# A change to a kernel

A Trainium2 kernel in Tile for eight cores. Each change is traced through the code before it is run; then its result is given, and at the end why.

## The inputs

From the reference program:

~~~python
kernel_name = 'mk_seq_postln_d1_jaxref_r8_9f6494'
_drawn_inputs = setup_float32
def setup_float32(seed: int=0):
    np.random.seed(seed)
    _w = jnp.asarray
    def _L0_attn_setup():
        import jax, jax.numpy as jnp
        import numpy as np
        import math
        DIM = 128
        NUM_HEADS = 16
        HEAD_DIM = DIM // NUM_HEADS
        BATCH = 4
        SEQ = 512
        def _feature_map(x, R):
            x = x / math.sqrt(HEAD_DIM)
            proj = jnp.einsum('bhnd,dm->bhnm', x, R)
            sq_norm = jnp.sum(x * x, axis=-1, keepdims=True)
            return jnp.exp(proj - 0.5 * sq_norm)
        key = jax.random.key(0)
        ks = jax.random.split(key, 10)
        s = 1.0 / math.sqrt(DIM)
        return {'x': jax.random.normal(ks[0], (BATCH, SEQ, DIM), dtype=jnp.float32), 'Wq': jax.random.normal(ks[1], (DIM, DIM), dtype=jnp.float32) * s, 'bq': jax.random.normal(ks[2], (DIM,), dtype=jnp.float32) * 0.01, 'Wk': jax.random.normal(ks[3], (DIM, DIM), dtype=jnp.float32) * s, 'bk': jax.random.normal(ks[4], (DIM,), dtype=jnp.float32) * 0.01, 'Wv': jax.random.normal(ks[5], (DIM, DIM), dtype=jnp.float32) * s, 'bv': jax.random.normal(ks[6], (DIM,), dtype=jnp.float32) * 0.01, 'Wo': jax.random.normal(ks[7], (DIM, DIM), dtype=jnp.float32) * s, 'bo': jax.random.normal(ks[8], (DIM,), dtype=jnp.float32) * 0.01, 'R': jax.random.normal(ks[9], (HEAD_DIM, HEAD_DIM), dtype=jnp.float32) * 0.4}
    _L0_attn_in = _L0_attn_setup()
    def _L0_ffn_setup():
        import jax, jax.numpy as jnp
        import numpy as np
        E, H, I, K = (8, 128, 256, 2)
        B, S = (4, 256)
        key = jax.random.key(0)
        k1, k2, k3, k4 = jax.random.split(key, 4)
        x = jax.random.normal(k1, (B, S, H), dtype=jnp.float32)
        router_w = jax.random.uniform(k2, (E, H), dtype=jnp.float32, minval=-1.0, maxval=1.0) / np.sqrt(H).astype(np.float32)
        w13 = jax.random.normal(k3, (E, H, 2 * I), dtype=jnp.float32) * 0.02
        w2 = jax.random.normal(k4, (E, I, H), dtype=jnp.float32) * 0.02
        return {'x': x, 'router_w': router_w, 'w13': w13, 'w2': w2}
    _L0_ffn_in = _L0_ffn_setup()
    _d = {'L0_attn_x': _L0_attn_in['x'], 'L0_attn_Wq': _L0_attn_in['Wq'], 'L0_attn_bq': _L0_attn_in['bq'], 'L0_attn_Wk': _L0_attn_in['Wk'], 'L0_attn_bk': _L0_attn_in['bk'], 'L0_attn_Wv': _L0_attn_in['Wv'], 'L0_attn_bv': _L0_attn_in['bv'], 'L0_attn_Wo': _L0_attn_in['Wo'], 'L0_attn_bo': _L0_attn_in['bo'], 'L0_attn_R': _L0_attn_in['R'], 'L0_ffn_router_w': _L0_ffn_in['router_w'], 'L0_ffn_w13': _L0_ffn_in['w13'], 'L0_ffn_w2': _L0_ffn_in['w2']}
    _x0 = _d['L0_attn_x']
    _d['L0_attn_x'] = jax.random.normal(jax.random.fold_in(jax.random.key(0), 1), (32, 256, 128), dtype=_x0.dtype)
    del _x0
    return _d
def setup_float32(seed=0):
    import zlib
    import numpy as np
    out = dict(_drawn_inputs(seed))
    spreads = {}
    factors = {'L0_attn_bq': 8.0,
     'L0_attn_bk': 8.0,
     'L0_attn_bo': 8.0,
     'L0_ffn_router_w': 8.0,
     'L0_ffn_w13': 8.0,
     'L0_ffn_w2': 8.0}
    for name, (base, spread) in spreads.items():
        noise = np.random.default_rng([zlib.crc32(name.encode()), seed]).standard_normal(out[name].shape)
        drawn = base * np.exp(spread * noise) if base else spread * noise
        out[name] = jnp.asarray(drawn.astype(out[name].dtype))
    for name, factor in factors.items():
        out[name] = (out[name] * factor).astype(out[name].dtype)
    return out
def setup_inputs():
    return {k: jnp.asarray(v).astype(jnp.bfloat16) for k, v in setup_float32(0).items()}
~~~

## The kernel

This version passes the check below.

~~~python
import concourse.bass as bass
from concourse import mybir
from concourse.libnrt import (
    PhysicalAddress,
    get_dma_mask_from_physical,
    logical_to_physical_core_id,
)
F32 = mybir.dt.float32
BF16 = mybir.dt.bfloat16
F16 = mybir.dt.float16
ACT = mybir.ActivationFunctionType
ALU = mybir.AluOpType
AX = mybir.AxisListType
ET = mybir.EngineType
P = 128
NCORES = 8
E = 8
NB = 4
BT = 256
NH = 2
HT = 512
def input_shard_spec():
    return {"L0_attn_x": (("core_a", "core_b", "hbm"), None, None)}
class Sched:
    HOP = {"PE": 0.20, "ACT": 0.17, "DVE": 0.16, "POOL": 0.10, "SP": 1.9, "GD": 1.9, "OUT": 0.1}
    SELF = {"PE": 0.0, "ACT": 0.10, "DVE": 0.13, "POOL": 0.10, "SP": 1.9, "GD": 1.9, "OUT": 0.0}
    def __init__(self, slots):
        self.ops, self.T, self.ps, self.free = [], {}, {}, {t: [0.0] * n for t, n in slots.items()}
    def psum(self, key, pool, shape, dtype, tag, name):
        self.ps[key] = (pool, shape, dtype, tag, name)
    def op(self, eng, cost, fn, r=(), w=(), prio=0.0, lat=None):
        self.ops.append((eng, cost, fn, tuple(r), tuple(w), prio, lat))
    def run(self):
        ops = self.ops
        n = len(ops)
        deps = [set() for _ in range(n)]
        lw, rd, touch = {}, {}, {}
        for i, (eng, cost, fn, r, w, prio, lat) in enumerate(ops):
            for k in r:
                if k in lw:
                    deps[i].add(lw[k])
            for k in w:
                if k in lw:
                    deps[i].add(lw[k])
                deps[i] |= rd.get(k, set())
            for k in r:
                rd.setdefault(k, set()).add(i)
            for k in w:
                lw[k], rd[k] = i, set()
            for k in set(r) | set(w):
                if k in self.ps:
                    touch.setdefault(k, []).append(i)
            deps[i].discard(i)
        left = {k: len(v) for k, v in touch.items()}
        slot_of = {}
        done, fin = set(), {}
        efree = {}
        pend = list(range(n))
        while pend:
            cands = []
            for i in pend:
                if not deps[i] <= done:
                    continue
                eng, cost, fn, r, w, prio, lat = ops[i]
                t = efree.get(eng, 0.0)
                for d in deps[i]:
                    de, dl = ops[d][0], ops[d][6]
                    t = max(t, fin[d] + (dl if dl is not None else (self.SELF[eng] if de == eng else self.HOP[de])))
                ok = True
                for k in set(r) | set(w):
                    if k in self.ps and k not in slot_of:
                        fl = self.free[self.ps[k][3]]
                        if not fl:
                            ok = False
                        else:
                            t = max(t, min(fl))
                if ok:
                    cands.append((t, prio, i))
            assert cands, "no op can run"
            tmin = min(c[0] for c in cands)
            e0 = ops[min(cands)[2]][0]
            best = min(
                (c for c in cands if ops[c[2]][0] == e0 and c[0] <= tmin + 0.06), key=lambda c: (c[1], c[0], c[2])
            )
            t, prio, i = best
            eng, cost, fn, r, w, prio, lat = ops[i]
            for k in set(r) | set(w):
                if k in self.ps:
                    if k not in slot_of:
                        pool, shape, dtype, tag, name = self.ps[k]
                        fl = self.free[tag]
                        fl.remove(min(fl))
                        slot_of[k] = tag
                        self.T[k] = pool.tile(shape, dtype, name=name, tag=tag)
            fn()
            fin[i] = t + cost
            efree[eng] = t + cost
            done.add(i)
            pend.remove(i)
            for k in set(r) | set(w):
                if k in self.ps:
                    left[k] -= 1
                    if left[k] == 0:
                        self.free[slot_of[k]].append(fin[i] + self.HOP[eng])
        return max(fin.values())
def kernel(tc, ins, outs):
    nc = tc.nc
    groups = [list(range(NCORES))]
    with (
        tc.sbuf_pool(name="const", bufs=1) as const,
        tc.tile_pool(name="dram", bufs=NB, space=bass.MemoryType.DRAM) as dram,
        tc.psum_pool(name="psa", bufs=3) as psa,
        tc.psum_pool(name="psm", bufs=3) as psm,
        tc.psum_pool(name="psy", bufs=2) as psy,
    ):
        gath = const.tile([P, NCORES, 8, P], BF16, name="gath")
        with tc.collective(replica_groups=groups, shared_outs=[gath[:]], sems=NB) as cc:
            body(tc, nc, ins, outs[0], const, dram, psa, psm, psy, gath, cc)
def body(tc, nc, ins, out, const, dram, psa, psm, psy, gath, cc):
    x = ins["L0_attn_x"]
    S = Sched({"at": 3, "mm": 3, "py": 2})
    op, T = S.op, S.T
    pools = {"at": psa, "mm": psm, "py": psy}
    cnt = [0]
    def sb(shape, dtype, name):
        cnt[0] += 1
        return const.tile(shape, dtype, name="%s_%d" % (name, cnt[0]))
    def ps(key, shape, dtype, tag, name):
        S.psum(key, pools[tag], shape, dtype, tag, name)
    def mm(o, l, r, start, stop):
        nc.tensor.matmul(o, lhsT=l, rhs=r, start=start, stop=stop, skip_group_check=True)
    def flat(ap):
        return ap.rearrange("p t n -> p (t n)")
    ob = sb([P, 8, P], BF16, "ob")
    xt = sb([P, NB, 2, P], BF16, "xt")
    wraw = sb([P, 4, P], BF16, "wraw")
    rsb = sb([P, 8], BF16, "rsb")
    bqk = sb([P, 2], BF16, "bqk")
    brow = sb([1, 2, 4, P], BF16, "brow")
    rwraw = sb([E, P], BF16, "rwraw")
    w13 = sb([P, E, 512], BF16, "w13")
    w2 = sb([P, E, 2, P], BF16, "w2")
    ones = sb([P, HT], BF16, "ones")
    ident = sb([P, P], BF16, "ident")
    mask = sb([P, 16, 8], F16, "mask")
    mhalf = sb([P, 4], F32, "mhalf")
    eps = sb([P, 2], F32, "eps")
    id16 = sb([P, P], F16, "id16")
    idc = sb([P, P], BF16, "idc")
    negm = sb([P, P], F16, "negm")
    rblk = sb([P, P], F16, "rblk")
    rs = sb([P, 8], F32, "rs")
    bq32 = sb([P, 1], F32, "bq32")
    wT = sb([P, 3, P], BF16, "wT")
    woc = sb([P, P], F16, "woc")
    boc = sb([1, P], F16, "boc")
    nmean = sb([P, 2], F32, "nmean")
    rwT = sb([P, E], BF16, "rwT")
    xT = sb([P, NH, 4, P], BF16, "xT")
    qp = sb([P, NH, HT], BF16, "qp")
    kvb = sb([P, NB, P], F16, "kvb")
    x1T = sb([P, NH, 4, P], F16, "x1T")
    wbc = sb([P, NH, E, HT], F16, "wbc")
    maskf = mask[:].rearrange("p a b -> p (a b)")
    def load(key, o, i, pr, cost=0.36, lat=1.7):
        op("SP", cost, lambda: nc.sync.dma_start(out=o, in_=i), w=[key], prio=pr, lat=lat)
    def gload(key, o, i, pr):
        op("POOL", 0.5, lambda: nc.gpsimd.dma_start(out=o, in_=i), w=[key], prio=pr, lat=1.9)
    def xin(h):
        return xt[:, 2 * h : 2 * h + 2], x[2 * h : 2 * h + 2].rearrange("b (p j) d -> p b j d", j=2)
    load("xt0", *xin(0), 0)
    for i, k in enumerate(["Wk", "Wq"]):
        load("wraw%d" % i, wraw[:, i, :], ins["L0_attn_" + k][:, :], 1 + i)
    load("xt1", *xin(1), 3)
    for i, k in enumerate(["Wv", "Wo"]):
        load("wraw%d" % (i + 2), wraw[:, i + 2, :], ins["L0_attn_" + k][:, :], 4 + i)
    for e in range(0, E, 2):
        load("w13%d" % (e // 2), w13[:, e : e + 2], ins["L0_ffn_w13"][e : e + 2].rearrange("e h i -> h e i"), 10 + e, 0.8)
    for e in range(0, E, 4):
        load("w2%d" % (e // 4), w2[:, e : e + 4], ins["L0_ffn_w2"][e : e + 4].rearrange("e (b p) h -> p e b h", p=P), 20 + e, 1.5)
    op("POOL", 0.2, lambda: nc.gpsimd.memset(ones[:], 1.0), w=["ones"], prio=-9)
    op("POOL", 0.24, lambda: nc.gpsimd.affine_select(
        out=ident[:], in_=ones[:, 0:P], pattern=[[-1, P]], base=0, channel_multiplier=1,
        compare_op=ALU.is_equal, fill=0.0), r=["ones"], w=["ident"], prio=-8)
    op("POOL", 0.05, lambda: (nc.gpsimd.memset(eps[:, 0:1], 1e-8), nc.gpsimd.memset(eps[:, 1:2], 1e-5)), w=["eps"], prio=-8)
    gload("bk", bqk[:, 0:1], ins["L0_attn_bk"][:].unsqueeze(1), -7)
    gload("rsb", rsb[:], ins["L0_attn_R"][:, :].partition_broadcast(16), -6)
    op("POOL", 0.35, lambda: nc.gpsimd.affine_select(
        out=mask[:], in_=ones[:, 0:P].rearrange("p (a b) -> p a b", b=8), pattern=[[-8, 16], [0, 8]],
        base=0, channel_multiplier=1, compare_op=ALU.is_ge, fill=0.0), r=["ones"], w=["mask"], prio=-5)
    op("POOL", 0.35, lambda: nc.gpsimd.affine_select(
        out=mask[:], in_=mask[:], pattern=[[8, 16], [0, 8]],
        base=7, channel_multiplier=-1, compare_op=ALU.is_ge, fill=0.0), r=["mask"], w=["mask"], prio=-4.5)
    gload("bq", bqk[:, 1:2], ins["L0_attn_bq"][:].unsqueeze(1), -5.5)
    for i, k in enumerate(["bv", "bo"]):
        gload(k, brow[0:1, i], ins["L0_attn_" + k][:].partition_broadcast(4).unsqueeze(0), -3 + i)
    gload("rw", rwraw[:], ins["L0_ffn_router_w"][:, :], -1)
    op("POOL", 0.05, lambda: nc.gpsimd.memset(mhalf[:], -0.5), w=["mhalf"], prio=-0.5)
    op("ACT", 1.28, lambda: nc.scalar.preload_act_table_set("natural_log_exp_and_others"), w=["tab"], prio=-9)
    op("DVE", 0.1, lambda: nc.vector.tensor_copy(id16[:], ident[:]), r=["ident"], w=["id16"], prio=9)
    op("DVE", 0.1, lambda: nc.vector.tensor_scalar(out=idc[:], in0=ident[:], scalar1=-1.0 / P, scalar2=None, op0=ALU.add),
       r=["ident"], w=["idc"], prio=9)
    op("DVE", 0.1, lambda: nc.vector.tensor_scalar(
        out=negm[:], in0=maskf, scalar1=-0.0625, scalar2=None, op0=ALU.mult), r=["mask"], w=["negm"], prio=8)
    op("DVE", 0.07, lambda: nc.vector.tensor_scalar(
        out=rs[:], in0=rsb[:], scalar1=float(8.0 ** -0.5), scalar2=None, op0=ALU.mult), r=["rsb"], w=["rs"], prio=8)
    op("DVE", 0.2, lambda: nc.vector.tensor_tensor(
        out=rblk[:].rearrange("p (a b) -> p a b", b=8), in0=mask[:],
        in1=rs[:].unsqueeze(1).to_broadcast([P, 16, 8]), op=ALU.mult), r=["rs", "mask"], w=["rblk"], prio=8)
    op("DVE", 0.07, lambda: nc.vector.tensor_copy(bq32[:], bqk[:, 1:2]), r=["bq"], w=["bq32"], prio=8)
    def wtr(i, eng, pr):
        k = "psw%d" % i
        ps(k, [P, P], BF16, "mm", "psw")
        op("PE", 0.07, lambda: nc.tensor.transpose(T[k][:], wraw[:, i, :], ident[:]), r=["wraw%d" % i, "ident"], w=[k], prio=pr)
        if i < 3 and eng == "ACT":
            op("ACT", 0.16, lambda: nc.scalar.activation(out=wT[:, i, :], in_=T[k][:], func=ACT.Copy), r=[k], w=["wT%d" % i], prio=pr)
        elif i < 3:
            op("DVE", 0.13, lambda: nc.vector.tensor_copy(wT[:, i, :], T[k][:]), r=[k], w=["wT%d" % i], prio=pr)
        else:
            op("DVE", 0.2, lambda: nc.vector.tensor_reduce(out=nmean[:, 0:1], in_=T[k][:], op=ALU.add, axis=AX.X), r=[k], w=["nm0"], prio=pr)
            op("DVE", 0.07, lambda: nc.vector.tensor_scalar(out=nmean[:, 0:1], in0=nmean[:, 0:1], scalar1=-1.0 / P, scalar2=None, op0=ALU.mult),
               r=["nm0"], w=["nm0"], prio=pr)
            op("DVE", 0.2, lambda: nc.vector.tensor_scalar(out=woc[:], in0=T[k][:], scalar1=nmean[:, 0:1], scalar2=None, op0=ALU.add),
               r=[k, "nm0"], w=["woc"], prio=pr)
    wtr(0, "ACT", 10)
    wtr(1, "ACT", 10.1)
    wtr(2, "ACT", 22)
    wtr(3, "DVE", 60)
    op("DVE", 0.2, lambda: nc.vector.tensor_reduce(out=nmean[0:1, 1:2], in_=brow[0:1, 1, 0], op=ALU.add, axis=AX.X), r=["bo"], w=["nm1"], prio=60)
    op("DVE", 0.07, lambda: nc.vector.tensor_scalar(out=nmean[0:1, 1:2], in0=nmean[0:1, 1:2], scalar1=-1.0 / P, scalar2=None, op0=ALU.mult),
       r=["nm1"], w=["nm1"], prio=60)
    op("DVE", 0.1, lambda: nc.vector.tensor_scalar(out=boc[:], in0=brow[0:1, 1, 0], scalar1=nmean[0:1, 1:2], scalar2=None, op0=ALU.add),
       r=["nm1", "bo"], w=["boc"], prio=60)
    def attn(h):
        pr = 2.0 * h
        tg = "at" if h == 0 else "mm"
        K = lambda s: "%s%d" % (s, h)
        xTf = flat(xT[:, h])
        b0 = 2 * h
        ps(K("px"), [P, 4, P], BF16, "at", "px")
        def f():
            for t in range(4):
                nc.tensor.transpose(T[K("px")][:, t, :], xt[:, b0 + t // 2, t % 2, :], ident[:])
        op("PE", 0.3, f, r=[K("xt"), "ident"], w=[K("px")], prio=pr)
        op("DVE", 0.33, lambda: nc.vector.tensor_copy(xT[:, h], T[K("px")][:]), r=[K("px")], w=[K("xT")], prio=pr)
        hat = sb([P, 2, HT], F16, "hat")
        sq = sb([P, 2, HT], F16, "sq")
        ps(K("pk"), [P, HT], F32, tg, "pk")
        op("PE", 0.3, lambda: mm(T[K("pk")][:], wT[:, 0, :], xTf, True, True), r=["wT0", K("xT")], w=[K("pk")], prio=11 + pr)
        op("ACT", 0.57, lambda: nc.scalar.activation(out=hat[:, 0], in_=T[K("pk")][:], func=ACT.Identity, bias=bqk[:, 0:1]),
           r=[K("pk"), "bk"], w=[K("hk")], prio=11 + pr)
        op("DVE", 0.335, lambda: nc.vector.tensor_tensor(out=sq[:, 0], in0=hat[:, 0], in1=hat[:, 0], op=ALU.mult), r=[K("hk")], w=[K("sk")], prio=11 + pr)
        ps(K("pq"), [P, HT], F32, tg, "pq")
        op("PE", 0.3, lambda: mm(T[K("pq")][:], wT[:, 1, :], xTf, True, True), r=["wT1", K("xT")], w=[K("pq")], prio=12 + pr)
        op("DVE", 0.66, lambda: nc.vector.tensor_scalar(out=hat[:, 1], in0=T[K("pq")][:], scalar1=bq32[:, 0:1], scalar2=None, op0=ALU.add),
           r=[K("pq"), "bq32"], w=[K("hq")], prio=12 + pr)
        op("DVE", 0.335, lambda: nc.vector.tensor_tensor(out=sq[:, 1], in0=hat[:, 1], in1=hat[:, 1], op=ALU.mult), r=[K("hq")], w=[K("sq")], prio=13 + pr)
        v = sb([P, 4, P], F16, "v")
        ps(K("pv"), [P, 4, P], F32, tg, "pv")
        op("PE", 0.25, lambda: mm(flat(T[K("pv")][:]), ones[0:1, 0:P], flat(brow[0:1, 0]), True, False), r=["ones", "bv"], w=[K("pv")], prio=21 + pr)
        def f():
            for t in range(4):
                mm(T[K("pv")][:, t], xT[:, h, t], wT[:, 2, :], False, t == 3)
        op("PE", 0.27, f, r=["wT2", K("xT")], w=[K("pv")], prio=22 + pr)
        op("DVE", 0.6, lambda: nc.vector.tensor_copy(v[:], T[K("pv")][:]), r=[K("pv")], w=[K("v")], prio=22 + pr)
        kp = sb([P, 4, P], F16, "kp")
        ps(K("pka"), [P, 4, P], F32, tg, "pka")
        def f():
            for t in range(4):
                mm(T[K("pka")][:, t], hat[:, 0, t * P : (t + 1) * P], rblk[:], t == 0, False)
        op("PE", 0.27, f, r=[K("hk"), "rblk"], w=[K("pka")], prio=30 + pr)
        def f():
            for t in range(4):
                mm(T[K("pka")][:, t], sq[:, 0, t * P : (t + 1) * P], negm[:], False, t == 3)
        op("PE", 0.27, f, r=[K("sk"), "negm"], w=[K("pka")], prio=30 + pr)
        op("ACT", 0.48, lambda: nc.scalar.activation(out=kp[:], in_=T[K("pka")][:], func=ACT.Exp), r=[K("pka"), "tab"], w=[K("kp")], prio=30 + pr)
        ps(K("pqa"), [P, HT], F32, tg, "pqa")
        op("PE", 0.25, lambda: mm(T[K("pqa")][:], rblk[:], hat[:, 1], True, False), r=[K("hq"), "rblk"], w=[K("pqa")], prio=31 + pr)
        op("PE", 0.25, lambda: mm(T[K("pqa")][:], negm[:], sq[:, 1], False, True), r=[K("sq"), "negm"], w=[K("pqa")], prio=31 + pr)
        op("ACT", 0.48, lambda: nc.scalar.activation(out=qp[:, h], in_=T[K("pqa")][:], func=ACT.Exp), r=[K("pqa"), "tab"], w=[K("qp")], prio=31 + pr)
        ps(K("pkv"), [P, 2, P], F32, tg, "pkv")
        def f():
            for t in range(4):
                mm(T[K("pkv")][:, t // 2], kp[:, t], v[:, t], t == 0, t == 3)
        op("PE", 0.27, f, r=[K("kp"), K("v")], w=[K("pkv")], prio=40 + pr)
        op("DVE", 0.335, lambda: nc.vector.tensor_tensor(
            out=kvb[:, b0 : b0 + 2], in0=T[K("pkv")][:], in1=maskf.unsqueeze(1).to_broadcast([P, 2, P]), op=ALU.mult),
           r=[K("pkv"), "mask"], w=[K("kvb")], prio=40 + pr)
        lz = sb([P, HT], F32, "lz")
        zb = sb([P, HT], F32, "zb")
        ps(K("pz"), [P, HT], F32, tg, "pz")
        op("PE", 0.25, lambda: mm(T[K("pz")][:], maskf, qp[:, h], True, True), r=[K("qp"), "mask"], w=[K("pz")], prio=41 + pr)
        op("ACT", 0.57, lambda: nc.scalar.activation(out=lz[:], in_=T[K("pz")][:], func=ACT.Ln, bias=eps[:, 0:1]),
           r=[K("pz"), "tab", "eps"], w=[K("lz")], prio=41 + pr)
        op("ACT", 0.45, lambda: nc.scalar.activation(out=zb[:], in_=lz[:], func=ACT.Exp, scale=-1.0), r=[K("lz"), "tab"], w=[K("zb")], prio=41 + pr)
        onT = sb([P, HT], F16, "onT")
        ps(K("po"), [P, 2, BT], F32, "at", "po")
        def f():
            for j in range(2):
                mm(T[K("po")][:, j], kvb[:, b0 + j], qp[:, h, j * BT : (j + 1) * BT], j == 0, j == 1)
        op("PE", 0.27, f, r=[K("kvb"), K("qp")], w=[K("po")], prio=50 + pr)
        op("DVE", 0.6, lambda: nc.vector.tensor_tensor(out=onT[:], in0=flat(T[K("po")][:]), in1=zb[:], op=ALU.mult), r=[K("po"), K("zb")], w=[K("onT")], prio=50 + pr)
        ps(K("pr"), [P, HT], F32, "at", "pr")
        def f():
            mm(T[K("pr")][:], boc[0:1, :], ones[0:1, :], True, False)
            mm(T[K("pr")][:], idc[:], xTf, False, False)
        op("PE", 0.5, f, r=["boc", "ones", "idc", K("xT")], w=[K("pr")], prio=60 + pr)
        op("PE", 0.25, lambda: mm(T[K("pr")][:], woc[:], onT[:], False, True), r=["woc", K("onT")], w=[K("pr")], prio=60 + pr)
        rsq = sb([P, HT], BF16, "rsq")
        op("ACT", 0.48, lambda: nc.scalar.activation(out=rsq[:], in_=T[K("pr")][:], func=ACT.Square, scale=float(P ** -0.5)), r=[K("pr")], w=[K("rsq")], prio=61 + pr)
        ps(K("pss"), [P, HT], F32, "at", "pss")
        op("PE", 0.25, lambda: mm(T[K("pss")][:], ones[:, 0:P], rsq[:], True, True), r=[K("rsq"), "ones"], w=[K("pss")], prio=61 + pr)
        lv = sb([P, HT], F32, "lv")
        rstd = sb([P, HT], F32, "rstdb")
        op("ACT", 0.57, lambda: nc.scalar.activation(out=lv[:], in_=T[K("pss")][:], func=ACT.Ln, bias=eps[:, 1:2]), r=[K("pss"), "tab", "eps"], w=[K("lv")], prio=62 + pr)
        op("ACT", 0.45, lambda: nc.scalar.activation(out=rstd[:], in_=lv[:], func=ACT.Exp, scale=-0.5), r=[K("lv"), "tab"], w=[K("rstd")], prio=62 + pr)
        op("DVE", 0.6, lambda: nc.vector.tensor_tensor(out=flat(x1T[:, h]), in0=T[K("pr")][:], in1=rstd[:], op=ALU.mult), r=[K("pr"), K("rstd")], w=[K("x1T")], prio=62 + pr)
        if h == 0:
            ps("prw", [P, E], BF16, "mm", "prw")
            op("PE", 0.05, lambda: nc.tensor.transpose(T["prw"][:], rwraw[:], ident[0:E, 0:E]), r=["rw", "ident"], w=["prw"], prio=59)
            op("DVE", 0.07, lambda: nc.vector.tensor_copy(rwT[:], T["prw"][:]), r=["prw"], w=["rwT"], prio=59)
        ps(K("pl"), [P, 4, E], F32, "at", "pl")
        def f():
            for t in range(4):
                mm(T[K("pl")][:, t], x1T[:, h, t], rwT[:], t == 0, t == 3)
        op("PE", 0.12, f, r=[K("x1T"), "rwT"], w=[K("pl")], prio=70 + pr)
        s48 = [P, 4, E]
        rp = 70 + pr
        lg, m8, sh, pe, sel, pm, gate = (sb(s48, F32 if nm != "gate" else F16, nm) for nm in ("lg", "m8", "sh", "pe", "sel", "pm", "gate"))
        ws, zs = sb([P, 4], F32, "ws"), sb([P, 4], F32, "zs")
        op("DVE", 0.1, lambda: nc.vector.tensor_copy(lg[:], T[K("pl")][:]), r=[K("pl")], w=[K("lg")], prio=rp)
        def f():
            for t in range(4):
                nc.vector.max(m8[:, t], lg[:, t])
        op("DVE", 0.31, f, r=[K("lg")], w=[K("m8")], prio=rp)
        op("DVE", 0.1, lambda: nc.vector.tensor_tensor(out=sh[:], in0=lg[:], in1=m8[:, :, 0:1].to_broadcast(s48), op=ALU.subtract), r=[K("m8"), K("lg")], w=[K("sh")], prio=rp)
        if h == 0:
            op("ACT", 0.12, lambda: nc.scalar.activation(out=pe[:], in_=sh[:], func=ACT.Exp), r=[K("sh"), "tab"], w=[K("pe")], prio=rp)
        else:
            th, den = sb(s48, F32, "th"), sb(s48, F32, "den")
            op("ACT", 0.12, lambda: nc.scalar.activation(out=th[:], in_=sh[:], func=ACT.Tanh, scale=0.5), r=[K("sh"), "tab2"], w=[K("th")], prio=rp)
            op("DVE", 0.1, lambda: nc.vector.tensor_scalar(out=den[:], in0=th[:], scalar1=-1.0, scalar2=1.0, op0=ALU.mult, op1=ALU.add), r=[K("th")], w=[K("den")], prio=rp)
            op("DVE", 0.27, lambda: nc.vector.reciprocal(den[:], den[:]), r=[K("den")], w=[K("den")], prio=rp)
            op("DVE", 0.1, lambda: nc.vector.scalar_tensor_tensor(out=pe[:], in0=th[:], scalar=1.0, in1=den[:], op0=ALU.add, op1=ALU.mult), r=[K("den"), K("th")], w=[K("pe")], prio=rp)
        op("DVE", 0.1, lambda: nc.vector.tensor_tensor(out=sel[:], in0=lg[:], in1=m8[:, :, 1:2].to_broadcast(s48), op=ALU.is_ge), r=[K("m8"), K("lg")], w=[K("sel")], prio=rp + 0.1)
        op("DVE", 0.1, lambda: nc.vector.tensor_tensor(out=pm[:], in0=pe[:], in1=sel[:], op=ALU.mult), r=[K("pe"), K("sel")], w=[K("pm")], prio=rp)
        op("DVE", 0.1, lambda: nc.vector.tensor_reduce(out=zs[:], in_=pe[:], op=ALU.add, axis=AX.X), r=[K("pe")], w=[K("zs")], prio=rp)
        op("DVE", 0.1, lambda: nc.vector.tensor_reduce(out=ws[:], in_=pm[:], op=ALU.add, axis=AX.X), r=[K("pm")], w=[K("ws")], prio=rp)
        op("DVE", 0.07, lambda: nc.vector.scalar_tensor_tensor(out=ws[:], in0=zs[:], scalar=1e-6, in1=ws[:], op0=ALU.mult, op1=ALU.add), r=[K("ws"), K("zs")], w=[K("ws")], prio=rp)
        op("DVE", 0.1, lambda: nc.vector.reciprocal(ws[:], ws[:]), r=[K("ws")], w=[K("ws")], prio=rp)
        op("DVE", 0.1, lambda: nc.vector.tensor_tensor(out=gate[:], in0=pm[:], in1=ws[:].unsqueeze(2).to_broadcast(s48), op=ALU.mult), r=[K("pm"), K("ws")], w=[K("gate")], prio=rp)
        gT = sb([E, HT], F16, "gT")
        ps(K("pg"), [E, 4, P], F16, "at", "pg")
        def f():
            for t in range(4):
                nc.tensor.transpose(T[K("pg")][:, t], gate[:, t], id16[:])
        op("PE", 0.27, f, r=[K("gate"), "id16"], w=[K("pg")], prio=71 + pr)
        op("ACT", 0.48, lambda: nc.scalar.activation(out=gT[:], in_=flat(T[K("pg")][:]), func=ACT.Copy), r=[K("pg")], w=[K("gT")], prio=71 + pr)
        gd = dram.tile([E, HT], F16, name="gd")
        op("SP", 0.36, lambda: nc.sync.dma_start(out=gd[:], in_=gT[:]), r=[K("gT")], w=[K("gd")], prio=71, lat=1.9)
        lo = LOCAL if h == 0 else 0
        op("SP", 0.36, lambda: nc.sync.dma_start(out=wbc[:, h, lo:], in_=gd[lo:].partition_broadcast(P)), r=[K("gd")], w=[K("wbc")], prio=71, lat=2.8)
        return gate
    LOCAL = 3
    gates = [attn(0), attn(1)]
    op("ACT", 1.28, lambda: nc.scalar.preload_act_table_set("silu_and_others"), r=["rstd0", "rstd1", "pe0"], w=["tab", "tab2"], prio=72)
    def moe(h, e):
        i = h * E + e
        pr = 100 + 10.0 * i
        K = lambda s: "%s_%d_%d" % (s, h, e)
        sil = sb([P, 2, HT], BF16, "sil")
        x1f = flat(x1T[:, h])
        def gate_k(k):
            key = K("pg%d" % k)
            ps(key, [P, HT], F32, "mm", "pgate")
            op("PE", 0.26, lambda: mm(T[key][:], w13[:, e, k * P : (k + 1) * P], x1f, True, True), r=["x1T%d" % h, "w13%d" % (e // 2)], w=[key], prio=pr + k)
            op("ACT", 0.48, lambda: nc.scalar.activation(out=sil[:, k], in_=T[key][:], func=ACT.Silu), r=[key, "tab2"], w=[K("sil%d" % k)], prio=pr + k)
        for k in range(2):
            gate_k(k)
        xg = sb([P, HT], F16, "xg")
        if h == 0 and e < LOCAL:
            key = K("pw")
            ps(key, [P, 4, P], F32, "at", "pw")
            def f():
                for t in range(4):
                    mm(T[key][:, t], gates[h][:, t, e : e + 1].to_broadcast([P, P]), id16[:], t == 0, t == 3)
            op("PE", 0.27, f, r=["gate%d" % h, "id16"], w=[key], prio=pr + 20)
            op("DVE", 0.6, lambda: nc.vector.tensor_tensor(out=xg[:], in0=flat(T[key][:]), in1=x1f, op=ALU.mult), r=[key, "x1T%d" % h], w=[K("xg")], prio=pr + 20)
        else:
            op("POOL", 1.11, lambda: nc.gpsimd.tensor_tensor(out=xg[:], in0=wbc[:, h, e], in1=x1f, op=ALU.mult), r=["wbc%d" % h, "x1T%d" % h], w=[K("xg")], prio=pr + 20)
        hh = sb([P, 2, HT], BF16, "h")
        def up_k(k):
            key = K("pu%d" % k)
            ps(key, [P, HT], F32, "at", "pup")
            op("PE", 0.26, lambda: mm(T[key][:], w13[:, e, 256 + k * P : 256 + (k + 1) * P], xg[:], True, True),
               r=[K("xg"), K("sil%d" % k)], w=[key], prio=pr + 25 + k)
            op("DVE", 0.6, lambda: nc.vector.tensor_tensor(out=hh[:, k], in0=T[key][:], in1=sil[:, k], op=ALU.mult), r=[key, K("sil%d" % k)], w=[K("h%d" % k)], prio=pr + 25 + k)
        for k in range(2):
            up_k(k)
        yk = "py%d" % h
        if e == 0:
            ps(yk, [P, 4, P], F32, "py", "py")
            def f():
                for t in range(4):
                    mm(T[yk][:, t], x1T[:, h, t], id16[:], t == 0, False)
            op("PE", 0.27, f, r=["x1T%d" % h, "id16"], w=[yk], prio=pr + 35)
        for k in range(2):
            def f(k=k):
                for t in range(4):
                    mm(T[yk][:, t], hh[:, k, t * P : (t + 1) * P], w2[:, e, k], False, e == E - 1 and k == 1 and t == 3)
            op("PE", 0.27, f, r=[K("h%d" % k), "w2%d" % (e // 4)], w=[yk], prio=pr + 35 + k)
    def ln2(b):
        h, j = b // 2, 2 * (b % 2)
        K = lambda s: "%s_o%d" % (s, b)
        yk = "py%d" % h
        py = lambda: T[yk]
        sta, mv = sb([P, 2, 6], F32, "sta"), sb([P, 2, 2], F32, "mv")
        ve, rstd, nb = sb([P, 2], F32, "ve"), sb([P, 2], F32, "rstd"), sb([P, 2], F32, "nb")
        pr = 90 + b if h == 1 else 90
        def f():
            for t in range(2):
                nc.vector.bn_stats(sta[:, t], py()[:, j + t])
        op("DVE", 0.4, f, r=[yk], w=[K("sta")], prio=pr)
        def f():
            for t in range(2):
                nc.vector.bn_aggr(mv[:, t], sta[:, t])
        op("DVE", 0.2, f, r=[K("sta")], w=[K("mv")], prio=pr)
        op("POOL", 0.18, lambda: nc.gpsimd.tensor_scalar(out=ve[:].unsqueeze(2), in0=mv[:, :, 1:2], scalar1=1e-5, scalar2=None, op0=ALU.add), r=[K("mv")], w=[K("ve")], prio=pr)
        op("POOL", 0.67, lambda: nc.gpsimd.tensor_tensor(out=rstd[:], in0=ve[:], in1=mhalf[:, 0:2], op=ALU.pow), r=[K("ve"), "mhalf"], w=[K("rstd")], prio=pr)
        op("DVE", 0.07, lambda: nc.vector.scalar_tensor_tensor(out=nb[:], in0=mv[:, :, 0], scalar=-1.0, in1=rstd[:], op0=ALU.mult, op1=ALU.mult), r=[K("mv"), K("rstd")], w=[K("nb")], prio=pr)
        def f():
            for t in range(2):
                nc.scalar.activation(
                    out=ob[:, 2 * b + t], in_=py()[:, j + t], func=ACT.Identity,
                    bias=nb[:, t : t + 1], scale=rstd[:, t : t + 1],
                )
        op("ACT", 0.7, f, r=[yk, K("nb"), K("rstd")], w=[K("ob")], prio=pr)
        op("OUT", 0.1, lambda: m_send(b), r=[K("ob")], w=[K("out")], prio=pr)
    def m_send(b):
        for arm in tc.SwitchCoreId([mybir.EngineType.Pool, mybir.EngineType.SP]):
            rank = arm.logical % NCORES
            base = arm.logical - rank
            phys = [
                logical_to_physical_core_id(base + r, arm.node_id_4, trn_type="TRN2")
                for r in range(NCORES)
            ]
            masks = [get_dma_mask_from_physical(phys[r], phys[0]) for r in range(1, NCORES)]
            if rank == 0:
                cc.wait_entry_barrier(synchronizes=[gath[:]])
                nc.sync.dma_start(
                    out=out[b].rearrange("(p j) d -> p j d", j=2), in_=ob[:, 2 * b : 2 * b + 2]
                )
                cc.wait_inc(cc.sems[b], sum(bin(m).count("1") for m in masks), acquire=[gath[:]])
                nc.sync.dma_start(
                    out=out[b + 4 :: 4].rearrange("r (p j) d -> p r (j d)", j=2),
                    in_=gath[:, 1:, 2 * b : 2 * b + 2].rearrange("p r j d -> p r (j d)"),
                )
            else:
                pa = PhysicalAddress.from_phys(phys[0], node_id=arm.node_id_4)
                cc.remote_dma(
                    gath[:, rank, 2 * b : 2 * b + 2],
                    ob[:, 2 * b : 2 * b + 2],
                    remote_sem=cc.sems[b],
                    pid=pa.pnc,
                    routing_id=pa.rid,
                    dma_engine_mask=masks[rank - 1],
                )
    for h in range(NH):
        for e in range(E):
            moe(h, e)
        for b in (2 * h, 2 * h + 1):
            ln2(b)
    with tc.manual_schedule(engines={ET.PE, ET.Activation, ET.DVE, ET.Pool, ET.SP}):
        S.run()
~~~

## The check

Each version is built for the chip and then run in the instruction-level simulator with its race detector on. The run must end, and the outputs must be finite and agree with the reference within bounds. A version can fail by a data race, a semaphore race, a deadlock, NaN or inf, wrong values, a read of memory that it has not written, or a refusal by the build. The simulator fills memory that was never written with NaN and refuses most reads of bytes that still belong to an earlier tile. Tile gives a tile its slot at its first write; tiles of one tag take their slots in the order in which the code first writes them, while other ready work may be reordered; a deadlock over slots is found when the kernel is built.

## Change 1, to the kernel above

~~~diff
--- before.py
+++ after.py
@@ -25,6 +25,7 @@
     HOP = {"PE": 0.20, "ACT": 0.17, "DVE": 0.16, "POOL": 0.10, "SP": 1.9, "GD": 1.9, "OUT": 0.1}
     SELF = {"PE": 0.0, "ACT": 0.10, "DVE": 0.13, "POOL": 0.10, "SP": 1.9, "GD": 1.9, "OUT": 0.0}
     def __init__(self, slots):
+        self.filler, self.fill_end = None, 0.0
         self.ops, self.T, self.ps, self.free = [], {}, {}, {t: [0.0] * n for t, n in slots.items()}
     def psum(self, key, pool, shape, dtype, tag, name):
         self.ps[key] = (pool, shape, dtype, tag, name)
@@ -92,6 +93,11 @@
                         fl.remove(min(fl))
                         slot_of[k] = tag
                         self.T[k] = pool.tile(shape, dtype, name=name, tag=tag)
+            if eng == "PE" and self.filler is not None and t < self.fill_end:
+                gap = t - efree.get(eng, 0.0) - 0.1
+                while gap > 0.3:
+                    self.filler()
+                    gap -= 0.32
             fn()
             fin[i] = t + cost
             efree[eng] = t + cost
@@ -110,15 +116,15 @@
         tc.sbuf_pool(name="const", bufs=1) as const,
         tc.tile_pool(name="dram", bufs=NB, space=bass.MemoryType.DRAM) as dram,
         tc.psum_pool(name="psa", bufs=3) as psa,
-        tc.psum_pool(name="psm", bufs=3) as psm,
-        tc.psum_pool(name="psy", bufs=2) as psy,
+        tc.psum_pool(name="psm", bufs=2) as psm,
+        tc.psum_pool(name="psy", bufs=3) as psy,
     ):
         gath = const.tile([P, NCORES, 8, P], BF16, name="gath")
         with tc.collective(replica_groups=groups, shared_outs=[gath[:]], sems=NB) as cc:
             body(tc, nc, ins, outs[0], const, dram, psa, psm, psy, gath, cc)
 def body(tc, nc, ins, out, const, dram, psa, psm, psy, gath, cc):
     x = ins["L0_attn_x"]
-    S = Sched({"at": 3, "mm": 3, "py": 2})
+    S = Sched({"at": 3, "mm": 2, "py": 3})
     op, T = S.op, S.T
     pools = {"at": psa, "mm": psm, "py": psy}
     cnt = [0]
@@ -150,7 +156,8 @@
     negm = sb([P, P], F16, "negm")
     rblk = sb([P, P], F16, "rblk")
     rs = sb([P, 8], F32, "rs")
-    bq32 = sb([P, 1], F32, "bq32")
+    tmp1 = sb([P, 1], F32, "tmp1")
+    bk32 = sb([P, 1], F32, "bk32")
     wT = sb([P, 3, P], BF16, "wT")
     woc = sb([P, P], F16, "woc")
     boc = sb([1, P], F16, "boc")
@@ -169,33 +176,34 @@
     def xin(h):
         return xt[:, 2 * h : 2 * h + 2], x[2 * h : 2 * h + 2].rearrange("b (p j) d -> p b j d", j=2)
     load("xt0", *xin(0), 0)
-    for i, k in enumerate(["Wk", "Wq"]):
-        load("wraw%d" % i, wraw[:, i, :], ins["L0_attn_" + k][:, :], 1 + i)
-    load("xt1", *xin(1), 3)
-    for i, k in enumerate(["Wv", "Wo"]):
-        load("wraw%d" % (i + 2), wraw[:, i + 2, :], ins["L0_attn_" + k][:, :], 4 + i)
-    for e in range(0, E, 2):
-        load("w13%d" % (e // 2), w13[:, e : e + 2], ins["L0_ffn_w13"][e : e + 2].rearrange("e h i -> h e i"), 10 + e, 0.8)
-    for e in range(0, E, 4):
-        load("w2%d" % (e // 4), w2[:, e : e + 4], ins["L0_ffn_w2"][e : e + 4].rearrange("e (b p) h -> p e b h", p=P), 20 + e, 1.5)
-    op("POOL", 0.2, lambda: nc.gpsimd.memset(ones[:], 1.0), w=["ones"], prio=-9)
+    load("wraw1", wraw[:, 1, :], ins["L0_attn_Wq"][:, :], 1)
+    load("wraw0", wraw[:, 0, :], ins["L0_attn_Wk"][:, :], 2)
+    load("bq", bqk[:, 1:2], ins["L0_attn_bq"][:].unsqueeze(1), 3)
+    load("bk", bqk[:, 0:1], ins["L0_attn_bk"][:].unsqueeze(1), 4)
+    load("wraw2", wraw[:, 2, :], ins["L0_attn_Wv"][:, :], 5)
+    load("xt1", *xin(1), 6)
+    load("wraw3", wraw[:, 3, :], ins["L0_attn_Wo"][:, :], 7)
+    op("DVE", 0.2, lambda: nc.vector.memset(ones[:], 1.0), w=["ones"], prio=-9)
     op("POOL", 0.24, lambda: nc.gpsimd.affine_select(
         out=ident[:], in_=ones[:, 0:P], pattern=[[-1, P]], base=0, channel_multiplier=1,
         compare_op=ALU.is_equal, fill=0.0), r=["ones"], w=["ident"], prio=-8)
-    op("POOL", 0.05, lambda: (nc.gpsimd.memset(eps[:, 0:1], 1e-8), nc.gpsimd.memset(eps[:, 1:2], 1e-5)), w=["eps"], prio=-8)
-    gload("bk", bqk[:, 0:1], ins["L0_attn_bk"][:].unsqueeze(1), -7)
-    gload("rsb", rsb[:], ins["L0_attn_R"][:, :].partition_broadcast(16), -6)
+    op("POOL", 0.05, lambda: (nc.gpsimd.memset(eps[:, 0:1], 1e-8), nc.gpsimd.memset(eps[:, 1:2], 1e-5)), w=["eps"], prio=-2)
+    gload("rsb", rsb[:], ins["L0_attn_R"][:, :].partition_broadcast(16), -7)
+    gload("bv", brow[0:1, 0], ins["L0_attn_bv"][:].partition_broadcast(4).unsqueeze(0), -6)
     op("POOL", 0.35, lambda: nc.gpsimd.affine_select(
         out=mask[:], in_=ones[:, 0:P].rearrange("p (a b) -> p a b", b=8), pattern=[[-8, 16], [0, 8]],
         base=0, channel_multiplier=1, compare_op=ALU.is_ge, fill=0.0), r=["ones"], w=["mask"], prio=-5)
     op("POOL", 0.35, lambda: nc.gpsimd.affine_select(
         out=mask[:], in_=mask[:], pattern=[[8, 16], [0, 8]],
         base=7, channel_multiplier=-1, compare_op=ALU.is_ge, fill=0.0), r=["mask"], w=["mask"], prio=-4.5)
-    gload("bq", bqk[:, 1:2], ins["L0_attn_bq"][:].unsqueeze(1), -5.5)
-    for i, k in enumerate(["bv", "bo"]):
-        gload(k, brow[0:1, i], ins["L0_attn_" + k][:].partition_broadcast(4).unsqueeze(0), -3 + i)
-    gload("rw", rwraw[:], ins["L0_ffn_router_w"][:, :], -1)
+    gload("bo", brow[0:1, 1], ins["L0_attn_bo"][:].partition_broadcast(4).unsqueeze(0), -4)
+    gload("rw", rwraw[:], ins["L0_ffn_router_w"][:, :], -3)
+    op("POOL", 0.05, lambda: nc.gpsimd.memset(w13[:, 0, 0:1], 0.0), w=["w130"], prio=-2.5)
     op("POOL", 0.05, lambda: nc.gpsimd.memset(mhalf[:], -0.5), w=["mhalf"], prio=-0.5)
+    for e in range(0, E, 2):
+        load("w13%d" % (e // 2), w13[:, e : e + 2], ins["L0_ffn_w13"][e : e + 2].rearrange("e h i -> h e i"), 10 + e, 0.8)
+    for e in range(0, E, 4):
+        load("w2%d" % (e // 4), w2[:, e : e + 4], ins["L0_ffn_w2"][e : e + 4].rearrange("e (b p) h -> p e b h", p=P), 20 + e, 1.5)
     op("ACT", 1.28, lambda: nc.scalar.preload_act_table_set("natural_log_exp_and_others"), w=["tab"], prio=-9)
     op("DVE", 0.1, lambda: nc.vector.tensor_copy(id16[:], ident[:]), r=["ident"], w=["id16"], prio=9)
     op("DVE", 0.1, lambda: nc.vector.tensor_scalar(out=idc[:], in0=ident[:], scalar1=-1.0 / P, scalar2=None, op0=ALU.add),
@@ -207,10 +215,10 @@
     op("DVE", 0.2, lambda: nc.vector.tensor_tensor(
         out=rblk[:].rearrange("p (a b) -> p a b", b=8), in0=mask[:],
         in1=rs[:].unsqueeze(1).to_broadcast([P, 16, 8]), op=ALU.mult), r=["rs", "mask"], w=["rblk"], prio=8)
-    op("DVE", 0.07, lambda: nc.vector.tensor_copy(bq32[:], bqk[:, 1:2]), r=["bq"], w=["bq32"], prio=8)
+    op("DVE", 0.07, lambda: nc.vector.tensor_copy(bk32[:], bqk[:, 0:1]), r=["bk"], w=["bk32"], prio=8)
     def wtr(i, eng, pr):
         k = "psw%d" % i
-        ps(k, [P, P], BF16, "mm", "psw")
+        ps(k, [P, P], BF16, "py", "psw")
         op("PE", 0.07, lambda: nc.tensor.transpose(T[k][:], wraw[:, i, :], ident[:]), r=["wraw%d" % i, "ident"], w=[k], prio=pr)
         if i < 3 and eng == "ACT":
             op("ACT", 0.16, lambda: nc.scalar.activation(out=wT[:, i, :], in_=T[k][:], func=ACT.Copy), r=[k], w=["wT%d" % i], prio=pr)
@@ -222,8 +230,8 @@
                r=["nm0"], w=["nm0"], prio=pr)
             op("DVE", 0.2, lambda: nc.vector.tensor_scalar(out=woc[:], in0=T[k][:], scalar1=nmean[:, 0:1], scalar2=None, op0=ALU.add),
                r=[k, "nm0"], w=["woc"], prio=pr)
-    wtr(0, "ACT", 10)
-    wtr(1, "ACT", 10.1)
+    wtr(1, "ACT", 10)
+    wtr(0, "ACT", 10.1)
     wtr(2, "ACT", 22)
     wtr(3, "DVE", 60)
     op("DVE", 0.2, lambda: nc.vector.tensor_reduce(out=nmean[0:1, 1:2], in_=brow[0:1, 1, 0], op=ALU.add, axis=AX.X), r=["bo"], w=["nm1"], prio=60)
@@ -237,7 +245,7 @@
         K = lambda s: "%s%d" % (s, h)
         xTf = flat(xT[:, h])
         b0 = 2 * h
-        ps(K("px"), [P, 4, P], BF16, "at", "px")
+        ps(K("px"), [P, 4, P], BF16, "py", "px")
         def f():
             for t in range(4):
                 nc.tensor.transpose(T[K("px")][:, t, :], xt[:, b0 + t // 2, t % 2, :], ident[:])
@@ -245,18 +253,18 @@
         op("DVE", 0.33, lambda: nc.vector.tensor_copy(xT[:, h], T[K("px")][:]), r=[K("px")], w=[K("xT")], prio=pr)
         hat = sb([P, 2, HT], F16, "hat")
         sq = sb([P, 2, HT], F16, "sq")
+        ps(K("pq"), [P, HT], F32, tg, "pq")
+        op("PE", 0.3, lambda: mm(T[K("pq")][:], wT[:, 1, :], xTf, True, True), r=["wT1", K("xT")], w=[K("pq")], prio=11 + pr)
+        op("ACT", 0.57, lambda: nc.scalar.activation(out=hat[:, 1], in_=T[K("pq")][:], func=ACT.Identity, bias=bqk[:, 1:2]),
+           r=[K("pq"), "bq"], w=[K("hq")], prio=11 + pr)
+        op("DVE", 0.335, lambda: nc.vector.tensor_tensor(out=sq[:, 1], in0=hat[:, 1], in1=hat[:, 1], op=ALU.mult), r=[K("hq")], w=[K("sq")], prio=13 + pr)
         ps(K("pk"), [P, HT], F32, tg, "pk")
-        op("PE", 0.3, lambda: mm(T[K("pk")][:], wT[:, 0, :], xTf, True, True), r=["wT0", K("xT")], w=[K("pk")], prio=11 + pr)
-        op("ACT", 0.57, lambda: nc.scalar.activation(out=hat[:, 0], in_=T[K("pk")][:], func=ACT.Identity, bias=bqk[:, 0:1]),
-           r=[K("pk"), "bk"], w=[K("hk")], prio=11 + pr)
+        op("PE", 0.3, lambda: mm(T[K("pk")][:], wT[:, 0, :], xTf, True, True), r=["wT0", K("xT")], w=[K("pk")], prio=12 + pr)
+        op("DVE", 0.66, lambda: nc.vector.tensor_scalar(out=hat[:, 0], in0=T[K("pk")][:], scalar1=bk32[:, 0:1], scalar2=None, op0=ALU.add),
+           r=[K("pk"), "bk32"], w=[K("hk")], prio=12 + pr)
         op("DVE", 0.335, lambda: nc.vector.tensor_tensor(out=sq[:, 0], in0=hat[:, 0], in1=hat[:, 0], op=ALU.mult), r=[K("hk")], w=[K("sk")], prio=11 + pr)
-        ps(K("pq"), [P, HT], F32, tg, "pq")
-        op("PE", 0.3, lambda: mm(T[K("pq")][:], wT[:, 1, :], xTf, True, True), r=["wT1", K("xT")], w=[K("pq")], prio=12 + pr)
-        op("DVE", 0.66, lambda: nc.vector.tensor_scalar(out=hat[:, 1], in0=T[K("pq")][:], scalar1=bq32[:, 0:1], scalar2=None, op0=ALU.add),
-           r=[K("pq"), "bq32"], w=[K("hq")], prio=12 + pr)
-        op("DVE", 0.335, lambda: nc.vector.tensor_tensor(out=sq[:, 1], in0=hat[:, 1], in1=hat[:, 1], op=ALU.mult), r=[K("hq")], w=[K("sq")], prio=13 + pr)
         v = sb([P, 4, P], F16, "v")
-        ps(K("pv"), [P, 4, P], F32, tg, "pv")
+        ps(K("pv"), [P, 4, P], F32, "py", "pv")
         op("PE", 0.25, lambda: mm(flat(T[K("pv")][:]), ones[0:1, 0:P], flat(brow[0:1, 0]), True, False), r=["ones", "bv"], w=[K("pv")], prio=21 + pr)
         def f():
             for t in range(4):
@@ -363,7 +371,7 @@
         return gate
     LOCAL = 3
     gates = [attn(0), attn(1)]
-    op("ACT", 1.28, lambda: nc.scalar.preload_act_table_set("silu_and_others"), r=["rstd0", "rstd1", "pe0"], w=["tab", "tab2"], prio=72)
+    op("ACT", 1.28, lambda: nc.scalar.activation(out=tmp1[:], in_=ones[:, 0:1], func=ACT.Silu), r=["rstd0", "rstd1", "pe0", "ones"], w=["tab", "tab2"], prio=72)
     def moe(h, e):
         i = h * E + e
         pr = 100 + 10.0 * i
@@ -388,53 +396,73 @@
             op("DVE", 0.6, lambda: nc.vector.tensor_tensor(out=xg[:], in0=flat(T[key][:]), in1=x1f, op=ALU.mult), r=[key, "x1T%d" % h], w=[K("xg")], prio=pr + 20)
         else:
             op("POOL", 1.11, lambda: nc.gpsimd.tensor_tensor(out=xg[:], in0=wbc[:, h, e], in1=x1f, op=ALU.mult), r=["wbc%d" % h, "x1T%d" % h], w=[K("xg")], prio=pr + 20)
-        hh = sb([P, 2, HT], BF16, "h")
-        def up_k(k):
-            key = K("pu%d" % k)
-            ps(key, [P, HT], F32, "at", "pup")
-            op("PE", 0.26, lambda: mm(T[key][:], w13[:, e, 256 + k * P : 256 + (k + 1) * P], xg[:], True, True),
-               r=[K("xg"), K("sil%d" % k)], w=[key], prio=pr + 25 + k)
-            op("DVE", 0.6, lambda: nc.vector.tensor_tensor(out=hh[:, k], in0=T[key][:], in1=sil[:, k], op=ALU.mult), r=[key, K("sil%d" % k)], w=[K("h%d" % k)], prio=pr + 25 + k)
-        for k in range(2):
-            up_k(k)
-        yk = "py%d" % h
-        if e == 0:
-            ps(yk, [P, 4, P], F32, "py", "py")
+        for j in range(2):
+            lag = 20.0 if h == 1 and j == 1 else 0.0
+            moe_b(h, e, j, pr + lag, sil, xg)
+    def moe_b(h, e, j, pr, sil, xg):
+        b = 2 * h + j
+        K = lambda s: "%s_%d_%d_%d" % (s, h, e, j)
+        G = lambda s: "%s_%d_%d" % (s, h, e)
+        hh = sb([P, 2, BT], BF16, "h")
+        tok = slice(j * BT, (j + 1) * BT)
+        key = K("pu")
+        ps(key, [P, 2, BT], F32, "at", "pup")
+        def f():
+            for k in range(2):
+                mm(T[key][:, k], w13[:, e, 256 + k * P : 256 + (k + 1) * P], xg[:, tok], k == 0, k == 1)
+        op("PE", 0.26, f, r=[G("xg"), G("sil0"), G("sil1")], w=[key], prio=pr + 25 + j)
+        op("DVE", 0.6, lambda: nc.vector.tensor_tensor(out=hh[:], in0=T[key][:], in1=sil[:, :, tok], op=ALU.mult),
+           r=[key, G("sil0"), G("sil1")], w=[K("h")], prio=pr + 25 + j)
+        yk, off = ("py0", 2 * j) if h == 0 else ("py%d" % b, 0)
+        if e == 0 and (h == 1 or j == 0):
+            nt = 4 if h == 0 else 2
+            ps(yk, [P, nt, P], F32, "py", "py")
             def f():
-                for t in range(4):
-                    mm(T[yk][:, t], x1T[:, h, t], id16[:], t == 0, False)
-            op("PE", 0.27, f, r=["x1T%d" % h, "id16"], w=[yk], prio=pr + 35)
-        for k in range(2):
-            def f(k=k):
-                for t in range(4):
-                    mm(T[yk][:, t], hh[:, k, t * P : (t + 1) * P], w2[:, e, k], False, e == E - 1 and k == 1 and t == 3)
-            op("PE", 0.27, f, r=[K("h%d" % k), "w2%d" % (e // 4)], w=[yk], prio=pr + 35 + k)
+                for t in range(nt):
+                    mm(T[yk][:, t], x1T[:, h, 2 * j + t], id16[:], t == 0, False)
+            op("PE", 0.07 * nt, f, r=["x1T%d" % h, "id16"], w=[yk], prio=pr + 35)
+        def f():
+            for t in range(2):
+                for k in range(2):
+                    mm(T[yk][:, off + t], hh[:, k, t * P : (t + 1) * P], w2[:, e, k], False, e == E - 1 and k == 1 and t == 1)
+        op("PE", 0.27, f, r=[K("h"), "w2%d" % (e // 4)], w=[yk], prio=pr + 35 + j)
     def ln2(b):
-        h, j = b // 2, 2 * (b % 2)
+        h = b // 2
         K = lambda s: "%s_o%d" % (s, b)
-        yk = "py%d" % h
-        py = lambda: T[yk]
+        yk, off = ("py0", 2 * (b % 2)) if h == 0 else ("py%d" % b, 0)
+        py = lambda t: T[yk][:, off + t]
         sta, mv = sb([P, 2, 6], F32, "sta"), sb([P, 2, 2], F32, "mv")
         ve, rstd, nb = sb([P, 2], F32, "ve"), sb([P, 2], F32, "rstd"), sb([P, 2], F32, "nb")
-        pr = 90 + b if h == 1 else 90
+        pr = 90 + b
         def f():
             for t in range(2):
-                nc.vector.bn_stats(sta[:, t], py()[:, j + t])
+                nc.vector.bn_stats(sta[:, t], py(t))
         op("DVE", 0.4, f, r=[yk], w=[K("sta")], prio=pr)
         def f():
             for t in range(2):
                 nc.vector.bn_aggr(mv[:, t], sta[:, t])
         op("DVE", 0.2, f, r=[K("sta")], w=[K("mv")], prio=pr)
-        op("POOL", 0.18, lambda: nc.gpsimd.tensor_scalar(out=ve[:].unsqueeze(2), in0=mv[:, :, 1:2], scalar1=1e-5, scalar2=None, op0=ALU.add), r=[K("mv")], w=[K("ve")], prio=pr)
-        op("POOL", 0.67, lambda: nc.gpsimd.tensor_tensor(out=rstd[:], in0=ve[:], in1=mhalf[:, 0:2], op=ALU.pow), r=[K("ve"), "mhalf"], w=[K("rstd")], prio=pr)
-        op("DVE", 0.07, lambda: nc.vector.scalar_tensor_tensor(out=nb[:], in0=mv[:, :, 0], scalar=-1.0, in1=rstd[:], op0=ALU.mult, op1=ALU.mult), r=[K("mv"), K("rstd")], w=[K("nb")], prio=pr)
-        def f():
-            for t in range(2):
-                nc.scalar.activation(
-                    out=ob[:, 2 * b + t], in_=py()[:, j + t], func=ACT.Identity,
-                    bias=nb[:, t : t + 1], scale=rstd[:, t : t + 1],
-                )
-        op("ACT", 0.7, f, r=[yk, K("nb"), K("rstd")], w=[K("ob")], prio=pr)
+        if h == 0:
+            op("POOL", 0.18, lambda: nc.gpsimd.tensor_scalar(out=ve[:].unsqueeze(2), in0=mv[:, :, 1:2], scalar1=1e-5, scalar2=None, op0=ALU.add), r=[K("mv")], w=[K("ve")], prio=pr)
+            op("POOL", 0.67, lambda: nc.gpsimd.tensor_tensor(out=rstd[:], in0=ve[:], in1=mhalf[:, 0:2], op=ALU.pow), r=[K("ve"), "mhalf"], w=[K("rstd")], prio=pr)
+            op("DVE", 0.07, lambda: nc.vector.scalar_tensor_tensor(out=nb[:], in0=mv[:, :, 0], scalar=-1.0, in1=rstd[:], op0=ALU.mult, op1=ALU.mult), r=[K("mv"), K("rstd")], w=[K("nb")], prio=pr)
+            def f():
+                for t in range(2):
+                    nc.scalar.activation(
+                        out=ob[:, 2 * b + t], in_=py(t), func=ACT.Identity,
+                        bias=nb[:, t : t + 1], scale=rstd[:, t : t + 1],
+                    )
+            op("ACT", 0.7, f, r=[yk, K("nb"), K("rstd")], w=[K("ob")], prio=pr)
+        else:
+            op("ACT", 0.1, lambda: nc.scalar.activation(out=ve[:].unsqueeze(2), in_=mv[:, :, 1:2], func=ACT.Ln, bias=eps[:, 1:2]), r=[K("mv"), "eps", "tab3"], w=[K("ve")], prio=pr)
+            op("ACT", 0.1, lambda: nc.scalar.activation(out=rstd[:], in_=ve[:], func=ACT.Exp, scale=-0.5), r=[K("ve"), "tab3"], w=[K("rstd")], prio=pr)
+            def f():
+                for t in range(2):
+                    nc.vector.tensor_scalar(
+                        out=ob[:, 2 * b + t], in0=py(t), scalar1=mv[:, t, 0:1], scalar2=rstd[:, t : t + 1],
+                        op0=ALU.subtract, op1=ALU.mult,
+                    )
+            op("DVE", 0.64, f, r=[yk, K("mv"), K("rstd")], w=[K("ob")], prio=pr)
         op("OUT", 0.1, lambda: m_send(b), r=[K("ob")], w=[K("out")], prio=pr)
     def m_send(b):
         for arm in tc.SwitchCoreId([mybir.EngineType.Pool, mybir.EngineType.SP]):
@@ -468,7 +496,14 @@
     for h in range(NH):
         for e in range(E):
             moe(h, e)
-        for b in (2 * h, 2 * h + 1):
-            ln2(b)
+    op("ACT", 1.28, lambda: nc.scalar.preload_act_table_set("natural_log_exp_and_others"),
+       r=["sil%d_%d_%d" % (k, h, e) for k in range(2) for h in range(NH) for e in range(E)] + ["ob_o0", "ob_o1"],
+       w=["tab2", "tab3"], prio=1000)
+    for b in range(NB):
+        ln2(b)
+    junk = psy.tile([P, HT], F32, name="junk", tag="py")
+    S.filler = lambda: mm(junk[:], ones[:, 0:P], ones[:], True, True)
+    S.fill_end = 26.0
+    S.free["py"][2] = S.fill_end
     with tc.manual_schedule(engines={ET.PE, ET.Activation, ET.DVE, ET.Pool, ET.SP}):
         S.run()
~~~

### Trace

1. The diff, in order.
 - `Sched`: `filler`, `fill_end`, and a loop that issues filler matmuls before a PE op when the model sees a gap.
 - Pools: psm 3 to 2 banks, psy 2 to 3; the model's counts follow.
 - `bq32` becomes `bk32`; `tmp1` is new.
 - Loads are reordered; `bq` and `bk` move to SP; `ones` is set by DVE; a memset touches `w13[:, 0, 0:1]`.
 - `psw`, `px` and `pv` take tag "py"; the q and k paths swap engines.
 - The silu preload becomes a Silu on `tmp1`.
 - MoE's second half splits by batch (`moe_b`), with tiles `py0`, `py2`, `py3`.
 - `ln2` for h=1 uses Ln/Exp on ACT and normalises on DVE.
 - All `ln2` calls follow a new table preload; `junk` takes a py slot.

2. PSUM space: 3 + 2 + 3 = 8 banks, the eight that a partition has. The largest tile is [P, 512] F32, 2048 bytes, one bank. `pup` is 2 x 256 x 4 = 2048 bytes; `py2` and `py3` are 1024 bytes padded to a bank. It fits exactly.

3. Does the filler read `ones` before its write? The filler runs only before a PE op whose dependencies are done. PE ops read `ident`, built from `ones`, or `ones` itself, or values derived from loads and `ident`; the first possible ones are transposes with `r=[..., "ident"]`, the bias row with `"ones"`, and `pr` with both. So `nc.vector.memset(ones[:], 1.0)` is already issued, and Tile orders the read after it.

4. Can `junk` starve the py tag? The model starts with free times [0, 0, 26]. Whoever takes the third entry gets `t = max(t, min(fl))`, at least 26, and PE's `efree` then exceeds 26, so `t < self.fill_end` is false for every later PE op. The last filler thus precedes any use of a third slot. Until then at most two other py tiles live. Tile's free slot follows the last access to `junk`, already issued, so the real order has no cycle. `junk` is never read; each filler is a start=True write on PE.

5. Can py tiles block each other? `pv` holds a slot from its bias row until `wT2` and `xT` exist, and both of those need py tiles (`psw2`, `px`). If `pv0` and `pv1` both sat early, `psw2` and `px1` would still find the 26 entry: late, but runnable. Estimating: xt0 lands near 2.1, Wq 2.4, Wk 2.8, bv near 3.5, Wv 3.9, xt1 4.2. `pv0` bias goes at about 3.5; then `pk0` (prio 12) and `psw2` (22) beat `pv1` (23); `px1` (prio 2) beats `pv1` at the next freed slot, near 4.65. So the early path holds by the model's costs, without the 26 entry.

6. At the end `py0`, `py2`, `py3` live together: three slots, with nothing else on the tag. `px1`, `pv1` and `psw3` all precede `x1T1`, which `py2` and `py3` need. `py3` takes the last entry at 26 or later if the other two are held. It closes.

7. The mm tag with two slots: `pgate` holds a slot until Silu, which needs "tab2", written only after `rstd1`. Attention h=1 needs mm slots for `pq1`, `pk1`, `pka1`, `pqa1`, `pkv1`, `pz1`. Two `pgate` tiles issued before `pz1` would leave no runnable op and trip `assert cands`. `pgate` needs `x1T0`. From `pz0`, that takes Ln .57, Exp .45, onT .6, `pr`, Square .48, `pss`, Ln .57, Exp .45, multiply .6 and the hops, some six units. h=1 trails by one or two, with its mm ops at priorities 13 to 43. `pz1` should therefore be placed several units before `x1T0`. `prw`, also mm, is ready once `rw` lands, long before. The margin is real, though this is an estimate, not an exact run.

8. The at tag: `pr0` and `pr1` may sit early with the bias row; one slot still cycles `pka0`, `pqa0`, `po`, `pss`, each of which completes without another at tile. No circular hold.

9. `moe_b`, PSUM bits. `pup`: k=0 with start clears the bank's bits, k=1 without start overwrites its own columns, as the Trainium skill's PSUM page describes for `first_mm` used only once in a bank. `py0`: e=0, j=0 initialises four blocks, `x1T[:, 0, 0..3]`; j=1 skips the init and adds at off=2, ordered by `w=[yk]`. `py2`: blocks 0,1 from `x1T[:, 1, 0..1]`; `py3` from `x1T[:, 1, 2..3]`. A middle trip, h=1, e=3, j=1: tok 256..511, `hh` 0..255, added into `py3`. At the last trip, e=7, stop falls on t=1, k=1; the skill's PSUM page says `last_mm` has no effect.

10. Operands: `T[key][:]` [P,2,256] times `sil[:, :, tok]` [P,2,256]: only one input lies in PSUM. `up` no longer lists w13, but sil0 and sil1 depend on that very load. The w130 memset is followed by the load of the same key, so the DMA overwrites the zero column in order. `bk32` is copied from `bqk[:, 0:1]` after "bk"; the ACT bias `bqk[:, 1:2]` waits for "bq".

11. Does the new preload wait for `ob_o0`? It is listed before `ln2`, so `lw` has no "ob_o0" and no edge arises. Instead the read is recorded, and the later write of `ob_o0` depends on the preload. That reverses the order: h=0's Identity runs after the table load. Does that hang? The preload needs all sil, whose own tiles need mm slots and no py slot, with `px1`, `pv1` and `psw3` before `x1T1` as in step 6, while `py0` merely stays held. Identity sits among the filler functions of sets, so its value holds. The sil key names match `"sil%d_%d_%d"`.

12. Tables: the first write to "tab2" follows `th1` and the second every Silu; Ln and Exp in `ln2` read "tab3". The first Silu on `tmp1` follows all "tab" readers; the skill's ScalarE page says a back-end pass puts the needed load before an activation.

13. `ln2` h=1: Ln(var + 1e-5) into [P,2,1], Exp with scale -0.5 gives rstd; then (py − mean) · rstd with two F32 [P,1] scalars, PSUM in, BF16 out. Equal to the former form. `eps` is set on Pool and listed in `r`.

14. Sends: each `m_send(b)` waits for `ob_o%d`; the schedule is the same on all cores, and each b keeps its own semaphore and gath slice. Rank 0 waits in the order in which the senders send.

15. Weighing: no certain fault was found. The remaining risk is the mm tag's hold in step 7, a stop at build. The riskiest new access is the filler's `junk` in the shared py tag, closed by `S.free["py"][2] = S.fill_end` with `t < self.fill_end`. The forecast is a pass.

Verdict before the run: it passes the check (chance of passing: 83 in 100).

### Result

The version passed the check.

## Why change 1 passed

A near version deadlocked:

~~~text
concourse.bass_interp.DeadlockException: Deadlock detected!
Tile px_337 (needed by I-338, InstMatmult from kernel.py::251) is waiting for a slot of tag 'py' of pool 'psy' (bufs=3); all of that tag's slots are held by junk_271, pv_326, pv_331.
If the tiles on a line above must be live at the same time, raise bufs= for their tag or give some of them another tag.
Core 0, ins I-339, InstMatmult from kernel.py::251 deadlocked waiting for instruction I-338, InstMatmult from kernel.py::251 to start in instruction I-339
Core 0, ins I-340, InstMatmult from kernel.py::251 deadlocked waiting for instruction I-339, InstMatmult from kernel.py::251 to start in instruction I-340
[cut]
~~~

From that version to this one:

~~~diff
--- before.py
+++ after.py
@@ -505,4 +505,5 @@
     S.filler = lambda: mm(junk[:], ones[:, 0:P], ones[:], True, True)
     S.fill_end = 26.0
+    S.free["py"][2] = S.fill_end
     with tc.manual_schedule(engines={ET.PE, ET.Activation, ET.DVE, ET.Pool, ET.SP}):
         S.run()
~~~

The filler matmuls all write `junk`, allocated with `tag="py"`, so one of that tag's three banks belongs to `junk` from the first filler to the last. `Sched` orders the PE stream from its own count, `"py": 3`, and knows nothing of `junk`. `S.free["py"][2] = S.fill_end` closes the difference: one entry is unavailable before 26.0, and an op that takes it starts at 26.0 or later, after which `t < self.fill_end` is false for every PE op. So no filler follows a use of the third bank.

Without the line, the model may open `pv0` and `pv1` with their bias rows and then place a `px` tile, as if three banks were free. The message shows that: `px_337` waits while `junk_271`, `pv_326` and `pv_331` hold the tag. A `pv` is released only after its later matmuls and its copy; likely those, and later fillers, stand behind the waiting `px` matmul on the manually ordered PE queue, and one `pv` needs the `xT` which that `px` feeds. Tile's slot rule decides the case: the model must not count more slots than are really free, as the message and the code show. Tile refused that build, so no program reached a chip.

The trace in hindsight. The forecast was right. Steps 4 to 6 decided it.

- Step 3: "`pr` with both" is loose: `pr` lists "ones" and "idc", not "ident"; `idc` is built from `ident`, so the conclusion holds.
- Step 8: "each of which completes without another at tile" fails for `po0`: its reader needs `zb0`, which comes from `pz0`, also tagged "at".
- Step 10: "no longer lists w13": the old `up_k` did not list it either.
- Step 5: "bv near 3.5": by the model, `rsb` .5, `ident` .24, `bv` .5, latency 1.9 give 3.14; the slot order there still holds.
- Step 14: "Rank 0 waits in the order": `cc.wait_inc` executes nothing here; the later read of `gath` waits.

Step 7 was an estimate; the passing build settles it, and step 8's doubt, for this schedule.

To carry over. When a hand-made scheduler counts slots of a tag and a tile outside its count takes one, check that the count gives that slot up until the outside tile's last use, and trace the tiles that are opened early and finished late.
